# A change to a kernel

A Trainium2 kernel in raw Bass. Each change is traced through the code before it is run; then its result is given, and at the end why.

## The inputs

From the reference program:

~~~python
kernel_name = 'mk_xattn_ffn_d1_seqx_r4_b9a22c'
~~~

The reference program's inputs, by name, type and shape:

~~~text
x: float32 [4, 512, 512]
ctx_1024: float32 [4, 512, 256]
L0_xattn_Wq: float32 [512, 512]
L0_xattn_bq: float32 [512]
L0_xattn_Wk: float32 [256, 512]
L0_xattn_bk: float32 [512]
L0_xattn_Wv: float32 [256, 512]
L0_xattn_bv: float32 [512]
L0_xattn_Wkv_dca: float32 [256, 1024]
L0_xattn_bkv_dca: float32 [1024]
L0_xattn_qn_w: float32 [32]
L0_xattn_qn_b: float32 [32]
L0_xattn_kn_w: float32 [32]
L0_xattn_kn_b: float32 [32]
L0_xattn_kn_dca_w: float32 [32]
L0_xattn_kn_dca_b: float32 [32]
L0_xattn_Wo: float32 [512, 512]
L0_xattn_bo: float32 [512]
L0_ffn_lut: float32 [16]
L0_ffn_gate_idx: int32 [1376, 512]
L0_ffn_up_idx: int32 [1376, 512]
L0_ffn_down_idx: int32 [512, 1376]
~~~

## The kernel

This version passes the check below. Parts that the changes do not touch are left out, as marked.

~~~python
from contextlib import ExitStack
import concourse.bass as bass
from concourse import mybir
F32 = mybir.dt.float32
F16 = mybir.dt.float16
I32 = mybir.dt.int32
ALU = mybir.AluOpType
ACT = mybir.ActivationFunctionType
AX_X = mybir.AxisListType.X
AX_XY = mybir.AxisListType.XY
P = 128
B, S, D = 4, 512, 512
KD = 256
H, HD = 16, 32
DCA = 16
INTER = 1376
NLUT = 16
T = S // P
KQ, KC = D // P, KD // P
G = H * HD // P
# ... lines 21 to 25 left out
IT = -(-INTER // P)
LAST = INTER - (IT - 1) * P
WCOLS = 2 * KQ * INTER + IT * D
NCH = 3 * IT
NJ, NR4 = 4, 4
STAGES, EARLY = 4, 1
QK_SCALE = float(HD) ** -0.5
WS = 256.0
EPS_X, EPS_H = 1e-5, 1e-6
SQ = HD + 1
# ... lines 36 to 39 left out
def gate_up_at(which, i, it):
    return block_at(it) + (which * KQ + i) * (P if it < IT - 1 else LAST)
def down_at(it):
    return block_at(it + 1) - D
# ... lines 44 to 49 left out
PIECES = ([(kind, it, half) for it in range(IT) for kind in ("gate", "up") for half in (0, 1)]
# ... lines 51 to 83 left out
MD = B * DCA
# ... lines 85 to 88 left out
def nth(batch, per, k):
    base, ahead = batch
    return base * per + (ahead * per + k)
# ... lines 92 to 96 left out
    return max(i for i, (kind, tile) in enumerate(units_of(batch)) if kind != "q" or tile <= t) + 1
def xattn_ffn(nc, A, out):
    nc.disable_value_cache = True
    ctx = ExitStack()
    with ctx:
        def sb(name, shape, dt):
            return ctx.enter_context(nc.sbuf_tensor(name, shape, dt))
        wf_hi = sb("wf_hi", [P, WCOLS], F16)
        wf_lo = sb("wf_lo", [P, WCOLS], F16)
# ... lines 106 to 109 left out
        wo = [sb(f"wo{i}", [P, G, D], F16) for i in range(2)]
        b16 = sb("b16", [P, D], F16)
        sel = {n: sb("sel_" + n, [P, P], F16) for n in ("q", "k", "d", "o")}
# ... lines 113 to 163 left out
        xT2 = tiles16(KQ)
# ... lines 165 to 168 left out
        x2 = cut(T * D).rearrange("p (t n) -> p t n", t=T)
        a_h = at[0]
        hT = tiles16(IT)
        ln2 = [arena[:, a_h + i * D:a_h + (i + 1) * D] for i in range(T)]
# ... lines 173 to 177 left out
        sg = [cut(D) for _ in range(2)]
        aT = [[qT[i][:, g, :] for g in range(G)] for i in range(2)]
# ... lines 180 to 188 left out
        x_first = [xs[0], xs[1], x2[:, 0, :], x2[:, 1, :]]
# ... lines 190 to 198 left out
        sum_q = cut(KQ * H).rearrange("p (k h) -> p k h", k=KQ)
# ... lines 200 to 209 left out
        l_idx = [wf_lo[:, i_at + i * 2 * STEP:i_at + (i + 1) * 2 * STEP].bitcast(I32) for i in range(STAGES)]
        l_c = [wf_lo[:, c_at + i * P:c_at + (i + 1) * P].rearrange("p (q k) -> p q k", q=NJ) for i in range(2)]
        l_small = wf_lo[:, c_at + 2 * P:WCOLS].bitcast(F32)
        eye4, eye4b = l_small[:, 0:32], l_small[:, 32:64]
        lut_w, lut_l, l_j = (l_small[:, 64 + 4 * i:68 + 4 * i] for i in range(3))
        lut_h = l_small[:, 76:78].bitcast(F16)
        assert i_at >= 0
# ... lines 217 to 225 stand in the diff
        names = """wq_in0 wq_in1 wq_in2 wq_in3 wk_in wv_in wd_in wo_in bias_in ln_in bv_in lut_in idx_in0 idx_in1 idx_in2 idx_in3
            idx_16 rep_in0 rep_in1
            ident_set eye_set caug_zero ind_set selb_set sel_set pat_set pool_chain dve_chain lut_ready j_set pick_set par_set bvs_set
            wq_sum wq_cent wq_hi wq_lo wk_sum wk_cent wk_hi wk_lo wv_hi wv_lo wd_sum wd_cent wd_hi wd_lo wo_hi wo_lo
            b_sum b_cent b_hi b_lo
            sq_eps oh_set oh_used l_out
            x_in0 x_in1 x_in2 x_in3 ctx_in res_in0 res_in1 res_in2 res_in3 out_stored0 out_stored1 out_stored2 out_stored3
            cT_hi cT_lo cd_in cd_hi cd_lo kd_set vd_in
            stat1 mean1 var1 rstd1 xn1 ps1 hi1 lo1 st1 xt1 stat2 mean2 var2 rstd2 xn2 ps2 hi2 lo2 st2 xt2
            proj_done v_done v_evac sq_set hsum_set hrstd_set qn_set tr_ps tr_hi tr_lo
            S_done max_set extra_set S_exp dca_max sd_set ed_set den_set ln_set shift_set c_hi c_set aug_ps aug_set
            ST_done probs_set pv_done aT_hi aT_lo wo_done x2_set
            gate_done up_done tanh_set gate_used h_set h_hi h_lo down_done down_evac""".split() + [f"idx_out{it}" for it in range(IT)]
        s = {n: ctx.enter_context(nc.semaphore(n)) for n in names}
        heads = lambda a: a.rearrange("p (h d) -> p h d", d=HD)
        rows = lambda it: P if it < IT - 1 else LAST
# ... lines 242 to 245 left out
        def _(sp):
            def load_x(t, src, dst):
                sp.dma_start(dst, src).then_inc(s[f"x_in{t}"], 16)
            flat = A["x"].rearrange("b s n -> (b s n)")
            flat_out = out.rearrange("b s n -> (b s n)")
            tile_of = lambda a, first: a[bass.ds(first, P * D)].rearrange("(p n) -> p n", n=D)
            xaddr = lambda base, ahead, t: base * (S * D) + (ahead * (S * D) + t * (P * D))
            def load_idx(it):
                if it >= STAGES:
                    sp.wait_ge(s["idx_16"], it - STAGES + 1)
                m = rows(it)
                gate_up = A["idx"][:, 0:2 * KQ * INTER].rearrange("p (i n) -> p i n", i=2 * KQ)[:, :, it * P:it * P + m]
                down = A["idx"][:, 2 * KQ * INTER + it * D:2 * KQ * INTER + (it + 1) * D]
                dst = l_idx[it % STAGES]
                sp.dma_start(dst[:, 0:2 * KQ * m].rearrange("p (i n) -> p i n", i=2 * KQ), gate_up).then_inc(s[f"idx_in{it % STAGES}"], 16)
                sp.dma_start(dst[:, 2 * KQ * m:2 * KQ * m + D], down).then_inc(s[f"idx_in{it % STAGES}"], 16)
            def store_idx(it):
                cols = slice(block_at(it), block_at(it + 1))
                sp.wait_ge(s["idx_16"], it + 1)
                sp.dma_start(idx16[:, cols], wf_hi[:, cols]).then_inc(s[f"idx_out{it}"], 16)
                if it + STAGES < IT:
                    load_idx(it + STAGES)
            def load_rep(c):
                lo, hi = CHUNKS[c]
                if c % 3 == 0:
                    sp.wait_ge(s[f"idx_out{c // 3}"], 16)
                if c >= 2:
                    sp.wait_ge(s["oh_set"], NJ * (c - 1))
                src = idx16[:, lo:hi].rearrange("(g k) n -> k g n", g=NR4)
                for r in range(NR4):
                    dst = l_rep[c % 2][r * 32:(r + 1) * 32, 0:NR4 * (hi - lo)].rearrange("p (g n) -> p g n", g=NR4)
                    sp.dma_start(dst, src).then_inc(s[f"rep_in{c % 2}"], 16)
            by_chunk = lambda name: A[name].rearrange("(k p) n -> p k n", p=P)
            load_x(0, tile_of(flat, xaddr(0, 0, 0)), x_first[0])
            for k in range(KQ):
                sp.dma_start(st_q[:, k, :], by_chunk("Wq")[:, k, :]).then_inc(s[f"wq_in{k}"], 16)
# ... lines 282 to 285 left out
            sp.dma_start(st_kv[0].rearrange("p (k n) -> p k n", k=KC), by_chunk("Wk")).then_inc(s["wk_in"], 16)
            sp.dma_start(st_kv[1].rearrange("p (k n) -> p k n", k=KC), by_chunk("Wv")).then_inc(s["wv_in"], 16)
            sp.dma_start(ctx_first.rearrange("p (k n) -> p k n", k=KC),
                         A["ctxT"][0].rearrange("(k p) n -> p k n", p=P)).then_inc(s["ctx_in"], 16)
            sp.dma_start(st_d, by_chunk("Wkv_dca")).then_inc(s["wd_in"], 16)
# ... lines 291 to 293 left out
            for i, name in enumerate(("qn_w", "qn_b", "kn_w", "kn_b", "kn_dca_w", "kn_dca_b")):
                sp.dma_start(st_ln[:, i, :], row(name, 0, HD).to_broadcast([P, HD])).then_inc(s["ln_in"], 16)
            sp.dma_start(bvm, A["bv"]).then_inc(s["bv_in"], 16)
            sp.dma_start(bvd, A["bvd"]).then_inc(s["bv_in"], 16)
# ... lines 298 to 303 left out
            sp.wait_ge(s["wd_lo"], 1)
            sp.dma_start(st_o.rearrange("p (k n) -> p k n", k=G), by_chunk("Wo")).then_inc(s["wo_in"], 16)
            def turn(kind, t, bt):
                st, dst = (x_st, xT) if kind == 1 else (x2_st, xT2)
                sp.wait_ge(s[f"hi{kind}"], nth(bt, T, t + 1))
                sp.dma_start_transpose(dst[0][:, :, t * P:(t + 1) * P], st[0][t]).then_inc(s[f"xt{kind}"], 16)
                sp.wait_ge(s[f"st{kind}"], nth((bt[0], bt[1] - 1) if kind == 1 else bt, T, t + 1))
                sp.dma_start_transpose(dst[1][:, :, t * P:(t + 1) * P], st[1][t]).then_inc(s[f"xt{kind}"], 16)
            def dca_values(bt):
                sp.wait_ge(s["v_evac"], nth_value(bt, len(values_of(bt))))
                b = sum(bt)
                sp.dma_start(v_sb[0:DCA, 0, :], vd[b * DCA:(b + 1) * DCA, :]).then_inc(s["vd_in"], 16)
            next_x = {4: (0, 1), 21: (2,), 24: (3,)}
            turn_x = {21: 0, 24: 1, 27: 2, 30: 3}
            for c in range(2, NCH):
# ... lines 319 to 324 left out
                for t in next_x.get(c, ()):
                    if t < 2:
                        sp.wait_ge(s["ps1"], T)
# ... lines 328 to 331 left out
            def load_residual(t, src):
                sp.dma_start(x2[:, t, :], src[:, t, :]).then_inc(s[f"res_in{t}"], 16)
            sp.wait_ge(s["oh_used"], NJ * NCH)
# ... lines 335 to 337 left out
            def load_context(b, done):
                sp.wait_ge(s["pv_done"], done)
                sp.dma_start(ctx_raw.rearrange("p (k n) -> p k n", k=KC),
                             A["ctxT"][bass.ds(b, 1)].rearrange("a (k p) n -> p (a k) n", p=P)).then_inc(s["ctx_in"], 16)
            load_context(1, G * T)
            def store(f, t):
                dst = tile_of(flat_out, (xaddr(f, 0, t)))
                sp.wait_ge(s["down_evac"], (f * T + (t + 1)))
                sp.dma_start(dst, x2[:, t, :]).then_inc(s[f"out_stored{t}"], 16)
            def replace(f, t, src):
                store(f, t)
                sp.wait_ge(s[f"out_stored{t}"], f * 16 + 16)
                load_residual(t, src)
            for b in range(B - 2):
                src = [tile_of(flat, (xaddr(b, 2, t))) for t in range(T)]
                res = residual_row((b + 1))
                for t in range(T):
                    turn(2, t, (b, 0))
# ... lines 356 to 359 left out
                for t in range(T):
                    turn(1, t, (b, 2))
# ... lines 362 to 365 left out
                for t in range(2, T):
                    replace(b, t, res)
                load_context((b + 2), (b * (G * T) + 2 * G * T))
            last = residual_row(B - 1)
            for t in range(T):
                turn(2, t, (B - 2, 0))
# ... lines 372 to 381 stand in the diff
            turns = [0]
            def take_wait():
                turns[0] = turns[0] % 4 + 1
                pool.tensor_tensor(idle[:, turns[0]:turns[0] + 1], mhalf[:, 0:1], mhalf[:, 0:1], ALU.mult)
            def link(ins):
                n[0] += 1
# ... lines 388 to 398 left out
            for i in range(2):
                last = pool.memset(sqs[i][:, :, HD:SQ], EPS_H * WS * WS)
            last.then_inc(s["sq_eps"], 1)
            pool.wait_ge(s["ident_set"], 2)
            pool.tensor_tensor(eye4, ident[:, 0:32], ident[:, 32:64], ALU.add).then_inc(s["eye_set"], 1)
            link(pool.memset(sel["o"][0:64, :], 0.0))
            link(pool.memset(sel["o"][64:P, :], 1.0 / 32))
            pool.memset(caug[:, :, :, :, :, :].rearrange("p t j e w c -> p (t j e w c)"), 0.0).then_inc(s["caug_zero"], 1)
            def selectors():
                pool.wait_ge(s["selb_set"], 1)
                pick = lambda i, n: sel_b[:, i:i + 1].to_broadcast([P, n])
                pool.tensor_scalar(sel["q"][:, :], pick(0, P), 1.0 / 8, 0.0, ALU.mult, ALU.add)
                pool.tensor_scalar(sel["k"][:, :], pick(1, P), 1.0 / 8, 0.0, ALU.mult, ALU.add)
                pool.tensor_scalar(sel["d"][:, 0:MD], pick(2, MD), 1.0 / 8, 0.0, ALU.mult, ALU.add).then_inc(s["sel_set"], 1)
                link(pool.tensor_tensor(eye4b, ident[:, 64:96], ident[:, 96:128], ALU.add))
                pool.tensor_tensor(eye4, eye4, eye4b, ALU.add).then_inc(s["eye_set"], 1)
                pool.wait_ge(s["eye_set"], 2)
            def convert(it):
# ... lines 417 to 422 left out
                pool.tensor_copy(wf_hi[:, lo:hi], l_idx[it % STAGES][:, 0:hi - lo]).then_inc(s["idx_16"], 1)
            def lookup_constants():
# ... lines 425 to 430 left out
                pool.tensor_tensor(l_c[1], eyes, lut_l.unsqueeze(2).to_broadcast([P, NJ, 32]), ALU.mult).then_inc(s["lut_ready"], 1)
# ... lines 432 to 436 left out
            def split_h(f, it):
                m = rows(it)
                pool.wait_ge(s["h_set"], nth(f, IT, it + 1))
                take_wait()
                pool.tensor_scalar(hT[0][0:m, it, :], sg[it % 2][0:m, :], 1.0, 0.0, ALU.mult, ALU.add).then_inc(s["h_hi"], 1)
                pool.wait_ge(s["h_hi"], nth(f, IT, it + 1))
                pool.tensor_tensor(hT[1][0:m, it, :], sg[it % 2][0:m, :], hT[0][0:m, it, :], ALU.subtract).then_inc(s["h_lo"], 1)
            def norm(kind, t, bt):
                i = t % 2
                pool.wait_ge(s[f"var{kind}"], nth(bt, T, t + 1))
                pool.tensor_tensor(xrstd[:, kind - 1, i:i + 1], xvar[:, kind - 1, i:i + 1], mhalf[:, 0:1],
                                   ALU.pow).then_inc(s[f"rstd{kind}"], 1)
            def dca_keys(bt):
# ... lines 450 to 453 left out
                cols = slice(sum(bt) * DCA, (sum(bt) + 1) * DCA)
                for i in range(2):
                    pool.tensor_copy(kT[i][:, :, 0:DCA], kd[i][:, :, cols]).then_inc(s["kd_set"], 1)
            def tail(b):
                for t in range(T):
                    norm(2, t, b)
# ... lines 460 to 498 left out
            norm(1, 2, (0, 0))
            norm(1, 3, (0, 0))
            def prepare(slot):
                if S_ONE <= slot < S_ONE + IT - 2:
                    convert(2 + slot - S_ONE)
            core((0, 0), nothing, prepare, (0, 1), None)
            def ffn_of(f):
                def between(slot):
                    for it in range(IT):
# ... lines 508 to 510 left out
            for b in range(B - 2):
                core((b, 1), nothing, ffn_of((b, 0)), (b, 2), (b, 0))
            core((B - 1, 0), nothing, ffn_of((B - 2, 0)), None, (B - 2, 0))
            tail((B - 1, 0))
            for it in range(IT):
                split_h((B - 1, 0), it)
        @block.scalar
        def _(act):
            for half in range(2):
                for at_row, n_, name in ((0, 8, "bq"), (8, 8, "bk"), (16, 16, "bkv_dca")):
                    act.dma_start(st_b[half * 32 + at_row:half * 32 + at_row + n_, :], row(name, 0, D).to_broadcast([n_, D])).then_inc(s["bias_in"], 16)
            act.dma_start(st_b[64:P, :], row("bo", 0, D).to_broadcast([64, D])).then_inc(s["bias_in"], 16)
            def lookup_out(c):
                lo, hi = CHUNKS[c]
                act.wait_ge(s["oh_used"], NJ * (c + 1))
                if lo < i_at <= hi - 1 or (c == 0 and i_at == 0):
                    act.wait_ge(s["idx_16"], IT)
                act.activation(wf_hi[:, lo:hi], ps[:, FB, 0:hi - lo], ACT.Copy)
                act.activation(wf_lo[:, lo:hi], ps[:, FB + 1, 0:hi - lo], ACT.Copy).then_inc(s["l_out"], 1)
            def tanh(f, it):
                m = rows(it)
# ... lines 532 to 538 stand in the diff
                               ps[:, bank, :].rearrange("p (k s) -> p k s", k=KQ), ACT.Copy).then_inc(s[f"hi{kind}"], 1)
            def stage(kind, t, bt):
                act.wait_ge(s[f"xn{kind}"], nth(bt, T, t + 1))
                src, st = (xs[t % 2], x_st) if kind == 1 else (ln2[t], x2_st)
                act.activation(st[0][t], src, ACT.Copy).then_inc(s[f"hi{kind}"], 1)
            def context_hi(bt, raw):
                act.wait_ge(s["ctx_in"], nth(bt, 16, 16))
                act.activation(cT[0].rearrange("p k s -> p (k s)"), raw, ACT.Copy).then_inc(s["cT_hi"], 1)
            def square(a, u, first):
# ... lines 548 to 551 left out
                act.activation(sqs[u % 2][0:n_, :, 0:HD], heads(ps[0:n_, proj_bank(u, first), :]), ACT.Square,
                               scale=float(HD) ** -0.5).then_inc(s["sq_set"], 1)
            def core(a, between, nxt, prev):
                units, keys = units_of(a), values_of(a)
                def values(i):
                    kind, t = keys[i]
                    act.wait_ge(s["v_done"], nth_value(a, i + 1))
                    n_, dst = (MD, vd[0:MD, :]) if kind == "d" else (P, v_sb[:, t, :])
                    act.activation(dst, ps[0:n_, VB + i % 2, :], ACT.Copy, scale=1.0 / WS).then_inc(s["v_evac"], 1)
                def rescale(u):
# ... lines 562 to 565 left out
                    src = ps[:, TB + u % 2, :].rearrange("p (g s) -> p g s", g=G)
                    y = ys[u % 2].rearrange("p (g s) -> p g s", g=G)
                    lo, hi, at_, w = {"q": (0, P, t * P, 0), "k": (0 if t else DCA, P, t * P, 2), "d": (0, MD, 0, 4)}[kind]
                    dst = {"q": qT, "k": kT, "d": kd}[kind][0]
                    act.activation(y[:, :, lo:hi], src[:, :, lo:hi], ACT.Identity, scale=par[:, w:w + 1], bias=par[:, w + 1:w + 2])
                    act.activation(dst[:, :, at_ + lo:at_ + hi], src[:, :, lo:hi], ACT.Identity,
                                   scale=par[:, w:w + 1], bias=par[:, w + 1:w + 2]).then_inc(s["tr_hi"], 1)
# ... lines 573 to 594 left out
                else:
# ... lines 596 to 602 left out
                    act.activation(b16[:, :], st_b, ACT.Copy, scale=WS).then_inc(s["b_hi"], 1)
# ... lines 604 to 607 left out
                    act.activation(fl(wv[0]), st_kv[1], ACT.Copy, scale=WS).then_inc(s["wv_hi"], 1)
# ... lines 609 to 612 left out
                    act.activation(fl(wk[0]), st_kv[0], ACT.Copy, scale=WS).then_inc(s["wk_hi"], 1)
# ... lines 614 to 618 left out
                    act.activation(wd[0][:, :, :], st_d, ACT.Copy, scale=WS).then_inc(s["wd_hi"], 1)
# ... lines 620 to 640 left out
                for m in range(NS):
# ... lines 642 to 646 left out
                    for j in range(2):
# ... lines 648 to 650 left out
                        last = act.activation(sc, sc, ACT.Exp, bias=nmax[:, 0, t, h:h + 1], accum_out=den[:, 0, t, h:h + 1])
# ... lines 652 to 665 left out
                def attn_hi(g):
                    act.wait_ge(s["pv_done"], nth(a, G * T, T * (g + 1)))
                    act.activation(aT[0][g], ps[:, pv_bank(g), :], ACT.Identity, bias=bvs[:, g:g + 1]).then_inc(s["aT_hi"], 1)
                for n_ in range(G * T):
                    for p in range(2):
# ... lines 671 to 674 left out
                        bank = SC + 2 * p
                        act.activation(probs[n_ % 2][:, 2 * p:2 * p + 2, :], ps[:, bank:bank + 2, :], ACT.Exp).then_inc(s["probs_set"], 1)
# ... lines 677 to 682 left out
            def dca_exp(a, t):
                act.wait_ge(s["sd_set"], nth(a, T, t + 1))
                part = sd[:, t * H:(t + 1) * H, :].rearrange("p r k -> p (r k)")
                act.activation(part, part, ACT.Exp).then_inc(s["ed_set"], 1)
            fl = lambda a: a[:, :, :].rearrange("p k n -> p (k n)")
            def query_hi(k):
                act.wait_ge(s["wq_cent"], k + 1)
                act.activation(wq[0][:, k, :], st_q[:, k, :], ACT.Copy, scale=WS).then_inc(s["wq_hi"], 1)
            def prepare(slot):
                if slot == S_ONE + 3:
                    act.wait_ge(s["wo_in"], 16)
                    act.activation(fl(wo[0]), st_o, ACT.Copy, scale=WS).then_inc(s["wo_hi"], 1)
# ... lines 695 to 699 left out
            def ffn_of(f):
                def between(slot):
                    for it in range(IT):
# ... lines 703 to 705 left out
            for b in range(B - 2):
                core((b, 1), ffn_of((b, 0)), (b, 2), (b, 0))
            core((B - 1, 0), ffn_of((B - 2, 0)), None, (B - 2, 0))
            for t in range(T):
                turn(2, t, LB2[t])
            for it in range(IT):
                tanh((B - 1, 0), it)
        @block.vector
        def _(dve):
# ... lines 715 to 728 left out
                for q in range(NJ):
                    if c:
                        dve.wait_ge(s["oh_used"], NJ * (c - 1) + q + 1)
                    dve.tensor_scalar(l_oh[q][:, 0:n_], l_rep[c % 2][:, 0:n_], l_j[:, q:q + 1], None, ALU.is_equal)\
                       .then_inc(s["oh_set"], 1)
            def use_gate(f, it):
# ... lines 735 to 753 stand in the diff
                    dve.wait_ge(s[f"x_in{t}"], nth(bt, 16, 16))
                else:
                    dve.wait_ge(s["x2_set"], nth(bt, T, t + 1))
                if t >= 2:
                    dve.wait_ge(s[f"xn{kind}"], nth(bt, T, t - 1))
                dve.bn_stats(stat[:, kk, i, :], src).then_inc(s[f"stat{kind}"], 1)
                dve.wait_ge(s[f"stat{kind}"], nth(bt, T, t + 1))
                take_wait()
                dve.bn_aggr(mv[:, kk, i, :], stat[:, kk, i, :]).then_inc(s[f"mean{kind}"], 1)
                dve.wait_ge(s[f"mean{kind}"], nth(bt, T, t + 1))
                dve.tensor_scalar(xvar[:, kk, i:i + 1], mv[:, kk, i, 1:2], EPS_X, None, ALU.add).then_inc(s[f"var{kind}"], 1)
            def standardise(kind, t, bt, src, dst):
                i, kk = t % 2, kind - 1
                dve.wait_ge(s[f"rstd{kind}"], nth(bt, T, t + 1))
                dve.tensor_scalar(dst, src, mv[:, kk, i, 0:1], xrstd[:, kk, i:i + 1], ALU.subtract, ALU.mult)\
                   .then_inc(s[f"xn{kind}"], 1)
            def norm(kind, t, bt):
                src, dst = (xs[t % 2], xs[t % 2]) if kind == 1 else (x2[:, t, :], ln2[t])
                moments(kind, t, bt, src)
                standardise(kind, t, bt, src, dst)
            def stage(kind, t, bt):
                staged = (bt[0], bt[1] - 1) if kind == 1 else bt
                dve.wait_ge(s[f"hi{kind}"], nth(bt, T, t + 1))
                src, st = (xs[t % 2], x_st) if kind == 1 else (ln2[t], x2_st)
                dve.tensor_tensor(st[1][t], src, st[0][t], ALU.subtract).then_inc(s[f"st{kind}"], 1)
            def turn(kind, t, bt, bank):
                dve.wait_ge(s[f"hi{kind}"], nth(bt, T, t + 1))
                cols = slice(t * P, (t + 1) * P)
                x_ = xT if kind == 1 else xT2
                dve.tensor_tensor(x_[1][:, :, cols], ps[:, bank, :].rearrange("p (k s) -> p k s", k=KQ),
                                  x_[0][:, :, cols], ALU.subtract).then_inc(s[f"lo{kind}"], 1)
            def residual(t, bt):
                dve.wait_ge(s[f"res_in{t}"], nth(bt, 16, 16))
                dve.wait_ge(s["wo_done"], nth(bt, T, t + 1))
                dve.scalar_tensor_tensor(out=x2[:, t, :], in0=ps[:, VB + t % 2, :], scalar=1.0 / WS, in1=x2[:, t, :],
                                         op0=ALU.mult, op1=ALU.add).then_inc(s["x2_set"], 1)
            def context_lo(bt, raw):
                fc = lambda a_: a_.rearrange("p k s -> p (k s)")
# ... lines 792 to 800 stand in the diff
                dve.wait_ge(s["sq_set"], nth_unit(a, u + 1))
                if u >= 2:
                    dve.wait_ge(s["hrstd_set"], nth_unit(a, u - 1))
                dve.tensor_reduce(hvar[0:n_, i, :], sqs[i][0:n_], AX_X, ALU.add).then_inc(s["hsum_set"], 1)
            def normalise(a, u, first):
                n_ = MD if units_of(a)[u][0] == "d" else P
# ... lines 807 to 809 left out
                dve.tensor_tensor(heads(qn[u % 2][0:n_, :]), heads(ps[0:n_, proj_bank(u, first), :]),
                                  hrstd[0:n_, u % 2, :].unsqueeze(2).to_broadcast([n_, H, HD]), ALU.mult).then_inc(s["qn_set"], 1)
            def core(a, between, nxt, prev):
                units = units_of(a)
                def low_half(u):
                    kind, t = units[u]
                    lo, hi, at_ = {"q": (0, P, t * P), "k": (0 if t else DCA, P, t * P), "d": (0, MD, 0)}[kind]
                    dst = {"q": qT, "k": kT, "d": kd}[kind]
                    cols = slice(at_ + lo, at_ + hi)
                    dve.wait_ge(s["tr_hi"], nth_unit(a, u + 1))
                    dve.tensor_tensor(dst[1][:, :, cols], ys[u % 2].rearrange("p (g s) -> p g s", g=G)[:, :, lo:hi], dst[0][:, :, cols],
                                      ALU.subtract).then_inc(s["tr_lo"], 1)
                dca = lambda t: sd[:, t * H:(t + 1) * H, :]
                def dca_top(t):
                    if prev is None:
                        dve.wait_ge(s["extra_set"], (t + 1) * H // 2)
                    elif t < T - 1:
# ... lines 827 to 830 left out
                def dca_shift(t):
                    dve.wait_ge(s["dca_max"], nth(a, T, t + 1))
                    dve.tensor_tensor(dca(t), dca(t), nmax[:, 1, t, :].unsqueeze(2).to_broadcast([P, H, DCA]), ALU.add).then_inc(s["sd_set"], 1)
                def dca_sum(t):
                    dve.wait_ge(s["ed_set"], nth(a, T, t + 1))
                    dve.tensor_reduce(den[:, 1, t, :], dca(t), AX_X, ALU.add).then_inc(s["den_set"], 1)
# ... lines 837 to 964 left out
                for w in range(2):
                    last = dve.tensor_tensor(caug[:, :, :, 0:G, w, 0], by_row(nmax, w), by_row(den, w), ALU.subtract)
# ... lines 967 to 969 left out
                for w in range(2):
                    last = dve.tensor_tensor(caug[:, :, :, 0:G, w, 1], by_row(shift, w), caug[:, :, :, 0:G, w, 0], ALU.subtract)
# ... lines 972 to 992 left out
            for r in range(NR4):
                for q in range(NJ):
                    last = dve.memset(l_j[r * 32:(r + 1) * 32, q:q + 1], float(NJ * r + q))
# ... lines 996 to 1002 left out
            def query_sums(k):
                dve.wait_ge(s[f"wq_in{k}"], 16)
                dve.tensor_reduce(sum_q[:, k, :], heads(st_q[:, k, :]), AX_X, ALU.add).then_inc(s["wq_sum"], 1)
            def query_centre(k):
                dve.wait_ge(s["wq_sum"], k + 1)
                dve.scalar_tensor_tensor(out=heads(st_q[:, k, :]), in0=spread(sum_q[:, k, :]), scalar=-1.0 / HD, in1=heads(st_q[:, k, :]),
                                         op0=ALU.mult, op1=ALU.add).then_inc(s["wq_cent"], 1)
# ... lines 1010 to 1012 left out
            def bias_sums():
                dve.wait_ge(s["bias_in"], 16 * 7)
                dve.tensor_reduce(sum_b[0:64, :], heads(st_b[0:64, :]), AX_X, ALU.add).then_inc(s["b_sum"], 1)
            def bias_centre():
                dve.wait_ge(s["b_sum"], 1)
                dve.scalar_tensor_tensor(out=heads(st_b[0:64, :]), in0=spread(sum_b[0:64, :]), scalar=-1.0 / HD, in1=heads(st_b[0:64, :]),
                                         op0=ALU.mult, op1=ALU.add).then_inc(s["b_cent"], 1)
            def bias_low():
                dve.wait_ge(s["b_hi"], 1)
                for lo in (32, 96):
                    rows_ = slice(lo, lo + 32)
                    low(b16[rows_, :], st_b[rows_, :], b16[rows_, :]).then_inc(s["b_lo"], 1)
            key = st_kv[0].rearrange("p (h d) -> p h d", d=HD)
            def key_sums():
                dve.wait_ge(s["wk_in"], 16)
                dve.tensor_reduce(sum_k, key, AX_X, ALU.add).then_inc(s["wk_sum"], 1)
            def key_centre():
                dve.wait_ge(s["wk_sum"], 1)
                dve.scalar_tensor_tensor(out=key, in0=spread(sum_k), scalar=-1.0 / HD, in1=key, op0=ALU.mult, op1=ALU.add).then_inc(s["wk_cent"], 1)
# ... lines 1032 to 1038 left out
            def extra_sums():
                dve.wait_ge(s["wd_in"], 16)
                dve.tensor_reduce(sum_d, dk, AX_X, ALU.add).then_inc(s["wd_sum"], 1)
            def extra_centre():
                dve.wait_ge(s["wd_sum"], 1)
                for k in range(KC):
                    last = dve.scalar_tensor_tensor(out=dk[:, k], in0=spread(sum_d[:, k, :]), scalar=-1.0 / HD, in1=dk[:, k],
                                                    op0=ALU.mult, op1=ALU.add)
                last.then_inc(s["wd_cent"], 1)
# ... lines 1048 to 1054 left out
            def parameters():
                dve.wait_ge(s["ln_in"], 16 * len(PARAMS))
                dve.wait_ge(s["eye_set"], 2)
                dve.tensor_tensor(sel_ln, st_ln, eye4.unsqueeze(1).to_broadcast([P, len(PARAMS), HD]), ALU.mult).then_inc(s["pick_set"], 1)
                dve.wait_ge(s["pick_set"], 1)
                link(dve.tensor_reduce(par[:, :], sel_ln, AX_X, ALU.add))
                dve.tensor_scalar(par[:, 0:2], par[:, 0:2], QK_SCALE, None, ALU.mult).then_inc(s["par_set"], 1)
            def value_bias():
                dve.wait_ge(s["bv_in"], 32)
                dve.tensor_tensor(bvs[:, :], bvm, bvd, ALU.add).then_inc(s["bvs_set"], 1)
                dve.wait_ge(s["caug_zero"], 1)
            def prepare(slot):
                if slot in (S_SHIFT, S_SHIFT + 1):
                    dve.wait_ge(s["wo_hi"], 1)
                    for g in (0, 1) if slot == S_SHIFT else (2, 3):
                        low(wo[1][:, g, :], st_o[:, g * D:(g + 1) * D], wo[0][:, g, :]).then_inc(s["wo_lo"], 1)
# ... lines 1071 to 1073 left out
            def ffn_of(f):
                def between(slot):
                    for it in range(IT):
# ... lines 1077 to 1079 left out
                            use_up(f, it)
                    for t in range(T):
                        if EVAC_AT[t] == slot:
                            use_down(f, t)
                return between
            for b in range(B - 2):
# ... lines 1086 to 1098 stand in the diff
            def product(dst, terms, first=True, stop=True):
                todo = []
                for lhs, rhs in terms:
                    if isinstance(lhs, list):
                        todo += [(lhs[0], rhs[0]), (lhs[0], rhs[1]), (lhs[1], rhs[0])]
                    else:
                        todo.append((lhs, rhs))
                for i, (l, r) in enumerate(todo):
# ... lines 1107 to 1113 stand in the diff
                    lo, hi = DOWN_PARTS[part]
# ... lines 1115 to 1127 stand in the diff
                    if hi == IT:
                        last.then_inc(s["down_done"], 1)
                    return
# ... lines 1131 to 1146 stand in the diff
                    last.then_inc(s[done], 1)
            def look_up(c):
                lo, hi = CHUNKS[c]
                w = hi - lo
                pe.wait_ge(*((s["l_out"], c) if c else (s["lut_ready"], 1)))
                for q in range(NJ):
                    pe.wait_ge(s["oh_set"], NJ * c + q + 1)
                    for a_ in range(2):
                        for g in range(NR4):
                            last = pe.matmul(ps[g * 32:(g + 1) * 32, FB + a_, 0:w], l_c[a_][:, q, :], l_oh[q][:, g * w:(g + 1) * w],
                                             start=(q == 0), stop=(q == NJ - 1), tile_position=(0, g * 32))
                    last.then_inc(s["oh_used"], 1)
            def turn(kind, t, bt, bank, src):
                pe.wait_ge(s[f"xn{kind}"], nth(bt, T, t + 1))
                for k in range(KQ):
                    last = pe.transpose(ps[:, bank, k * P:(k + 1) * P], src[:, k * P:(k + 1) * P], ident[:, :])
                last.then_inc(s[f"ps{kind}"], 1)
            def tail(b):
                pe.wait_ge(s["aT_lo"], nth(b, G, G))
                for t in range(T):
                    if t >= 2:
                        pe.wait_ge(s["x2_set"], nth(b, T, t - 1))
# ... lines 1169 to 1174 stand in the diff
                def project(u):
                    kind, t = units[u]
                    cols = slice(t * P, (t + 1) * P)
                    bank = proj_bank(u, prev is None)
                    if bank_free[u]:
                        pe.wait_ge(s["qn_set"], nth_unit(a, bank_free[u]))
                    elif prev is not None and u >= 2:
                        if nth(prev, T, 0):
                            pe.wait_ge(s["down_evac"], nth(prev, T, 0))
                    elif prev is not None:
                        pe.wait_ge(s["aT_lo"], nth(prev, G, G - 1 + u))
                    if kind == "q":
                        pe.wait_ge(*((s["lo1"], t + 1) if prev is None else (s["xt1"], nth(a, 32 * T, 0))))
                        for i in range(KQ):
                            if prev is None and u == 0:
                                pe.wait_ge(s["wq_lo"], i + 1)
                            product(ps[:, bank, :], [(both(lambda a_: xT[a_][:, i, cols]), both(lambda a_: wq[a_][:, i, :]))], i == 0, False)
# ... lines 1192 to 1194 left out
                        product(ps[:, bank, :], [(sel["q"][:, :], b16[:, :])], False, True).then_inc(s["proj_done"], 1)
# ... lines 1196 to 1201 left out
                    if kind == "d":
# ... lines 1203 to 1205 left out
                        keys = [(both(lambda a_: cd[a_][:, i, :]), both(lambda a_: wd[a_][:, i, 0:D])) for i in range(KC)]
# ... lines 1207 to 1211 left out
                    product(ps[0:n_, bank, :], keys).then_inc(s["proj_done"], 1)
                def project_values(i_):
                    kind, t = values[i_]
                    cols = slice(t * P, (t + 1) * P)
                    if i_ >= 2:
                        pe.wait_ge(s["v_evac"], nth_value(a, i_ - 1))
                    elif prev is not None:
                        pe.wait_ge(s["x2_set"], nth(prev, T, 3 + i_))
# ... lines 1220 to 1232 left out
                    product(ps[0:MD if kind == "d" else P, VB + i_ % 2, :], vals).then_inc(s["v_done"], 1)
                def turn_heads(u):
# ... lines 1235 to 1238 left out
                    for g in range(G):
                        last = pe.transpose(ps[:, TB + u % 2, g * P:g * P + n_], qn[u % 2][0:n_, g * P:(g + 1) * P], ident[0:n_, 0:n_])
                    last.then_inc(s["tr_ps"], 1)
# ... lines 1242 to 1278 left out
                def scores(m):
                    t, g = divmod(m // 2, G)
                    cols = slice(t * P, (t + 1) * P)
# ... lines 1282 to 1287 left out
                    for k, (x_, y_) in enumerate(((0, 0), (0, 1), (1, 0))):
                        for j in range(HG):
                            last = pe.matmul(ps[:, pair_bank(m + j // 2) + j % 2, :], qT[x_][of_head(j), g, cols], kT[y_][of_head(j), g, :],
                                             start=(k == 0), stop=(k == 2))
                            if k == 2 and j % 2:
                                last.then_inc(s["S_done"], 1)
# ... lines 1294 to 1302 left out
                for t in range(T):
                    last = pe.transpose(ps16(XB)[:, t * P:(t + 1) * P], caug[:, t].rearrange("p j e w c -> p (j e w c)"), ident_h[:, :])
                last.then_inc(s["aug_ps"], 1)
                between(S_SHIFT + 1)
                def scores_t(n_):
                    g, kt = divmod(n_, T)
                    cols = slice(kt * P, (kt + 1) * P)
# ... lines 1310 to 1318 left out
                    for j in range(HG):
                        last = pe.matmul(ps[:, SC + j, :], patT[of_head(j), min(kt, 1), g, :], caugT[of_head(j), :], start=False, stop=True)
                        if j % 2:
                            last.then_inc(s["ST_done"], 1)
                def weigh_values(n_):
# ... lines 1324 to 1327 left out
                    if kt == 0 and g >= 2:
                        pe.wait_ge(s["aT_lo"], nth(a, G, g - 1))
                    for j in range(HG):
                        h = g * HG + j
                        last = pe.matmul(ps[j * HD:(j + 1) * HD, pv_bank(g), :], v_sb[:, kt, h * HD:(h + 1) * HD], probs[n_ % 2][:, j, :],
                                         start=(kt == 0), stop=(kt == T - 1), tile_position=(0, j * HD))
                    last.then_inc(s["pv_done"], 1)
# ... lines 1335 to 1341 left out
            for t in range(2):
                turn(1, t, (0, 0), LB0[t], x_first[t])
# ... lines 1344 to 1350 left out
            pe.wait_ge(s["wo_lo"], G)
            def ffn_of(f):
                def between(slot):
                    for piece in pieces_in(slot):
                        ffn(f, piece)
                return between
# ... lines 1357 to 1367 stand in the diff
    from concourse.bass_utils import run_bass_kernel_spmd
    nc = bacc.Bacc("TRN2", target_bir_lowering=False, num_devices=1)
    src = {k.replace("L0_xattn_", "").replace("L0_ffn_", ""): np.asarray(v) for k, v in inputs.items()}
    arrays, args = {}, {}
    def give(name, a):
        a = np.ascontiguousarray(a)
# ... lines 1374 to 1386 left out
    gate = src["gate_idx"].T.reshape(KQ, P, INTER).transpose(1, 0, 2).reshape(P, KQ * INTER)
    up = src["up_idx"].T.reshape(KQ, P, INTER).transpose(1, 0, 2).reshape(P, KQ * INTER)
    down = np.pad(src["down_idx"].T, ((0, IT * P - INTER), (0, 0))).reshape(IT, P, D).transpose(1, 0, 2).reshape(P, IT * D)
    give("idx", np.concatenate([gate, up, down], axis=1))
    out = nc.dram_tensor("out", (B, S, D), F32, kind="ExternalOutput").ap()
# ... lines 1392 to 1394 left out
~~~

## The check

Each version is built for the chip and then run in the instruction-level simulator with its race detector on. The run must end, and the outputs must be finite and agree with the reference within bounds. A version can fail by a data race, a semaphore race, a deadlock, NaN or inf, wrong values, a read of memory that it has not written, or a refusal by the build. The simulator fills memory that was never written with NaN and refuses most reads of bytes that still belong to an earlier tile.

## Change 1, to the kernel above

~~~diff
--- before.py
+++ after.py
@@ -217,9 +217,13 @@
         ps = ctx.enter_context(nc.psum_tensor("ps", [P, 8, 512], F32))
         SC, VB, TB, AB, FB = 0, 0, 2, 4, 6
         XB = AB + 1
-        LB2 = (TB, TB + 1, FB, FB + 1)
+        LB2 = (TB, TB + 1, TB, TB + 1)
         LB0 = (VB, VB + 1, FB + 1, FB + 1)
         ps16 = lambda bank: ps[:, bank, :].bitcast(F16)
+        final = lambda f: sum(f) == B - 1
+        ffn_bank = lambda f, it: AB if final(f) and it % 2 else FB
+        down_bank = lambda f, t: (AB, XB, FB, FB + 1)[t] if final(f) else FB + t % 2
+        HALVES = (slice(0, D // 2), slice(D // 2, D))
         pair_bank = lambda m: (VB, AB, TB)[m % 3]
         pv_bank = lambda g: (XB, AB)[g % 2]
         proj_bank = lambda u, first: AB + (BANKS_0 if first else BANKS)[u]
@@ -372,10 +376,15 @@
             dca_values((B - 1, 0))
             for t in range(T):
                 replace(B - 2, t, last)
-            for t in range(T):
+            for t in range(T - 1):
                 store(B - 1, t)
-            for t in range(T):
+            end = tile_of(flat_out, xaddr(B - 1, 0, T - 1))
+            for i, part in enumerate(HALVES):
+                sp.wait_ge(s["down_evac"], B * T + i)
+                sp.dma_start(end[:, part], x2[:, T - 1, part]).then_inc(s[f"out_stored{T - 1}"], 16)
+            for t in range(T - 1):
                 sp.wait_ge(s[f"out_stored{t}"], 16 * B)
+            sp.wait_ge(s[f"out_stored{T - 1}"], 16 * (B + 1))
         @block.gpsimd
         def _(pool):
             n = [0]
@@ -532,7 +541,7 @@
                 act.wait_ge(s["gate_done"], nth(f, IT, it + 1))
                 if it >= 2:
                     act.wait_ge(s["h_lo"], nth(f, IT, it - 1))
-                act.activation(sg[it % 2][0:m, :], ps[0:m, FB, :], ACT.Tanh, scale=0.5 / WS).then_inc(s["tanh_set"], 1)
+                act.activation(sg[it % 2][0:m, :], ps[0:m, ffn_bank(f, it), :], ACT.Tanh, scale=0.5 / WS).then_inc(s["tanh_set"], 1)
             def turn(kind, t, bank):
                 act.wait_ge(s[f"ps{kind}"], t + 1)
                 act.activation((xT if kind == 1 else xT2)[0][:, :, t * P:(t + 1) * P],
@@ -735,19 +744,24 @@
                 m = rows(it)
                 g = sg[it % 2][0:m, :]
                 dve.wait_ge(s["tanh_set"], nth(f, IT, it + 1))
-                dve.scalar_tensor_tensor(out=g, in0=g, scalar=1.0, in1=ps[0:m, FB, :], op0=ALU.add, op1=ALU.mult)\
+                dve.scalar_tensor_tensor(out=g, in0=g, scalar=1.0, in1=ps[0:m, ffn_bank(f, it), :], op0=ALU.add, op1=ALU.mult)\
                     .then_inc(s["gate_used"], 1)
             def use_up(f, it):
                 m = rows(it)
                 g = sg[it % 2][0:m, :]
                 dve.wait_ge(s["gate_used"], nth(f, IT, it + 1))
                 dve.wait_ge(s["up_done"], nth(f, IT, it + 1))
-                dve.scalar_tensor_tensor(out=g, in0=g, scalar=0.5 / (WS * WS), in1=ps[0:m, FB + 1, :], op0=ALU.mult,
+                dve.scalar_tensor_tensor(out=g, in0=g, scalar=0.5 / (WS * WS), in1=ps[0:m, ffn_bank(f, it) + 1, :], op0=ALU.mult,
                                          op1=ALU.mult).then_inc(s["h_set"], 1)
             def use_down(f, t):
                 dve.wait_ge(s["down_done"], nth(f, T, t + 1))
-                dve.scalar_tensor_tensor(out=x2[:, t, :], in0=ps[:, FB + t % 2, :], scalar=1.0 / WS, in1=x2[:, t, :],
+                dve.scalar_tensor_tensor(out=x2[:, t, :], in0=ps[:, down_bank(f, t), :], scalar=1.0 / WS, in1=x2[:, t, :],
                                          op0=ALU.mult, op1=ALU.add).then_inc(s["down_evac"], 1)
+            def use_last_down(f):
+                for i, part in enumerate(HALVES):
+                    dve.wait_ge(s["down_done"], nth(f, T, T + i))
+                    dve.scalar_tensor_tensor(out=x2[:, T - 1, part], in0=ps[:, down_bank(f, T - 1), part], scalar=1.0 / WS,
+                                             in1=x2[:, T - 1, part], op0=ALU.mult, op1=ALU.add).then_inc(s["down_evac"], 1)
             def moments(kind, t, bt, src):
                 i, kk = t % 2, kind - 1
                 if kind == 1:
@@ -792,9 +806,23 @@
                 dve.wait_ge(s["cT_hi"], nth(bt, 1, 1))
                 dve.tensor_tensor(fc(cT[1]), raw, fc(cT[0]), ALU.subtract).then_inc(s["cT_lo"], 1)
             def tail(b):
-                for t in range(T):
-                    residual(t, b)
-                    norm(2, t, b)
+                rows_of = lambda t: x2[:, t, :]
+                residual(0, b)
+                moments(2, 0, b, rows_of(0))
+                standardise(2, 0, b, rows_of(0), ln2[0])
+                residual(1, b)
+                moments(2, 1, b, rows_of(1))
+                residual(2, b)
+                standardise(2, 1, b, rows_of(1), ln2[1])
+                moments(2, 2, b, rows_of(2))
+                turn(2, 0, b, LB2[0])
+                turn(2, 1, b, LB2[1])
+                standardise(2, 2, b, rows_of(2), ln2[2])
+                residual(3, b)
+                moments(2, 3, b, rows_of(3))
+                turn(2, 2, b, LB2[2])
+                standardise(2, 3, b, rows_of(3), ln2[3])
+                turn(2, 3, b, LB2[3])
             def variance(a, u):
                 i = u % 2
                 n_ = MD if units_of(a)[u][0] == "d" else P
@@ -1086,13 +1114,12 @@
                 core((b, 1), ffn_of((b, 0)), (b, 2), (b, 0))
             core((B - 1, 0), ffn_of((B - 2, 0)), None, (B - 2, 0))
             tail((B - 1, 0))
-            for t in range(T):
-                turn(2, t, (B - 1, 0), LB2[t])
             for it in range(IT):
                 use_gate((B - 1, 0), it)
                 use_up((B - 1, 0), it)
-            for t in range(T):
+            for t in range(T - 1):
                 use_down((B - 1, 0), t)
+            use_last_down((B - 1, 0))
         @block.tensor
         def _(pe):
             pe.wait_ge(s["ident_set"], 3)
@@ -1107,7 +1134,7 @@
                     last = pe.matmul(dst, l, r, start=(first and i == 0), stop=(stop and i == len(todo) - 1))
                 return last
             both = lambda f: [f(0), f(1)]
-            def ffn(f, piece, last_batch=False):
+            def ffn(f, piece):
                 wf = (wf_hi, wf_lo)
                 kind, a, part = piece
                 if kind == "down":
@@ -1115,13 +1142,15 @@
                     if a == 0:
                         pe.wait_ge(s["h_lo"], nth(f, IT, hi))
                     if part == 0:
-                        if a == 0:
+                        if final(f):
+                            pe.wait_ge(s["h_set" if a % 2 else "gate_used"], nth(f, IT, IT - (a < 2)))
+                        elif a == 0:
                             pe.wait_ge(s["gate_used"], nth(f, IT, IT))
                         elif a == 1:
                             pe.wait_ge(s["h_set"], nth(f, IT, IT))
                         else:
                             pe.wait_ge(s["down_evac"], nth(f, T, a - 1))
-                    last = product(ps[:, FB + a % 2, :],
+                    last = product(ps[:, down_bank(f, a), :],
                                    [(both(lambda a_: hT[a_][0:rows(i), i, a * P:(a + 1) * P]),
                                      both(lambda a_: wf[a_][0:rows(i), down_at(i):down_at(i) + D])) for i in range(lo, hi)],
                                    lo == 0, hi == IT)
@@ -1131,16 +1160,13 @@
                 m = rows(a)
                 o, used, done = (0, "gate_used", "gate_done") if kind == "gate" else (1, "h_set", "up_done")
                 if a == 0 and kind == "gate" and part == 0:
-                    if last_batch:
-                        pe.wait_ge(s["lo2"], T)
-                    else:
-                        pe.wait_ge(s["xt2"], nth(f, 32 * T, 32 * T))
+                    pe.wait_ge(s["xt2"], nth(f, 32 * T, 32 * T))
                 if part == 0:
                     if a:
-                        pe.wait_ge(s[used], nth(f, IT, a))
-                    elif not last_batch:
+                        pe.wait_ge(s[used], nth(f, IT, a - 1 if final(f) else a))
+                    else:
                         pe.wait_ge(s["qn_set"], nth_unit((f[0], f[1] + 1), 3 + o))
-                last = product(ps[0:m, FB + o, :],
+                last = product(ps[0:m, ffn_bank(f, a) + o, :],
                                [(both(lambda a_: wf[a_][:, gate_up_at(o, i, a):gate_up_at(o, i, a) + m]),
                                  both(lambda a_: xT2[a_][:, i, :])) for i in range(2 * part, 2 * part + 2)], part == 0, part == 1)
                 if part:
@@ -1169,6 +1195,36 @@
                     product(ps[:, VB + t % 2, :],
                             [(both(lambda a_: aT[a_][g][:, t * P:(t + 1) * P]), both(lambda a_: wo[a_][:, g, :])) for g in range(G)]
                             + [(sel["o"][:, :], b16[:, :])]).then_inc(s["wo_done"], 1)
+            def last_out(f, t):
+                cols = slice(t * P, (t + 1) * P)
+                head_rows = lambda g: (both(lambda a_: aT[a_][g][:, cols]), both(lambda a_: wo[a_][:, g, :]))
+                dst = ps[:, VB + t % 2, :]
+                if t >= 2:
+                    pe.wait_ge(s["x2_set"], nth(f, T, t - 1))
+                elif t == 0:
+                    pe.wait_ge(s["aT_lo"], nth(f, G, G - 1))
+                product(dst, [(sel["o"][:, :], b16[:, :])] + [head_rows(g) for g in range(G - 1)], True, False)
+                if t == 0:
+                    pe.wait_ge(s["aT_lo"], nth(f, G, G))
+                product(dst, [head_rows(G - 1)], False, True).then_inc(s["wo_done"], 1)
+            def last_half(f, kind, it, half):
+                o, done = (0, "gate_done") if kind == "gate" else (1, "up_done")
+                if kind == "gate" and it == 0:
+                    pe.wait_ge(s["lo2"], T // 2 * (half + 1))
+                m, cols = rows(it), HALVES[half]
+                wf = (wf_hi, wf_lo)
+                last = product(ps[0:m, ffn_bank(f, it) + o, cols],
+                               [(both(lambda a_: wf[a_][:, gate_up_at(o, i, it):gate_up_at(o, i, it) + m]),
+                                 both(lambda a_: xT2[a_][:, i, cols])) for i in range(KQ)])
+                if half:
+                    last.then_inc(s[done], 1)
+            def last_down(f):
+                wf = (wf_hi, wf_lo)
+                pe.wait_ge(s["h_set"], nth(f, IT, IT))
+                for cols in HALVES:
+                    product(ps[:, down_bank(f, T - 1), cols],
+                            [(both(lambda a_: hT[a_][0:rows(i), i, (T - 1) * P:T * P]),
+                              both(lambda a_: wf[a_][0:rows(i), down_at(i):down_at(i) + D][:, cols])) for i in range(IT)]).then_inc(s["down_done"], 1)
             def core(a, between, nxt, prev):
                 units, values = units_of(a), values_of(a)
                 bank_free = BANK_FREE_0 if prev is None else BANK_FREE
@@ -1357,11 +1413,30 @@
             for b in range(B - 2):
                 core((b, 1), ffn_of((b, 0)), (b, 2), (b, 0))
             core((B - 1, 0), ffn_of((B - 2, 0)), None, (B - 2, 0))
-            tail((B - 1, 0))
-            for t in range(T):
-                turn(2, t, (B - 1, 0), LB2[t], ln2[t])
-            for piece in PIECES:
-                ffn((B - 1, 0), piece, True)
+            end = (B - 1, 0)
+            def turn_last(t):
+                if t >= 2:
+                    pe.wait_ge(s["lo2"], t - 1)
+                turn(2, t, end, LB2[t], ln2[t])
+            last_out(end, 0)
+            last_out(end, 1)
+            last_out(end, 2)
+            turn_last(0)
+            turn_last(1)
+            last_out(end, 3)
+            turn_last(2)
+            last_half(end, "gate", 0, 0)
+            last_half(end, "up", 0, 0)
+            turn_last(3)
+            last_half(end, "gate", 1, 0)
+            last_half(end, "up", 1, 0)
+            for it in range(2):
+                last_half(end, "gate", it, 1)
+                last_half(end, "up", it, 1)
+            for kind, a, part in PIECES:
+                if kind != "down" and a >= 2 or kind == "down" and a < T - 1:
+                    ffn(end, (kind, a, part))
+            last_down(end)
 def kernel(**inputs):
     import numpy as np
     import concourse.bacc as bacc
~~~

### Trace

1. Hunks in the diff's order.
   - Constants: `LB2` moves from banks (2,3,6,7) to (2,3,2,3). New are `final`, `ffn_bank` (4 for odd `it` of the final batch, else 6), `down_bank` ((4,5,6,7) in the final batch) and `HALVES` (0:256, 256:512).
   - sp: the last output tile is stored as two halves; `down_evac` is waited at 16 and 17, and `out_stored3` at 80.
   - act: tanh reads `ffn_bank`.
   - dve: `use_gate`, `use_up` and `use_down` follow the bank functions. `use_last_down` reads `ps[:, 7, part]` in two halves.
   - dve `tail`: residual, moments, standardise and turn are interleaved.
   - dve end: the turn loop goes, and three `use_down` plus `use_last_down` stand there.
   - pe `ffn`: the final-batch waits and banks change; `last_batch` goes.
   - pe: new `last_out`, `last_half` and `last_down`.
   - pe end: a new issue order.

2. `last_out` on banks 0 and 1. `last_out(end, 0)` waits `aT_lo >= 12+3 = 15`, one short of the old wait. Could ACT still read bank 0 through the last `Exp` of `probs`? `weigh_values(15)` uses `probs[1]`, so PE must have its probabilities before it. That function's own waits are among the left-out lines; the printed `pv_done` then `aT_hi` chain rests on them. PE runs matmuls in program order, so the write to bank 0 follows that dependency. Head group 3 is multiplied only after `aT_lo >= 16`. Group 0 opens with `sel["o"]` and start, and the last head stops it. `last_out(2)` waits `x2_set >= 13` (residual 0 has read bank 0) and `last_out(3)` waits 14. Closed by those two waits.

3. Does the new DVE order cycle with PE, ACT and Pool?
   - `residual(0)` needs `wo_done` 13. `standardise(0)` needs Pool's `rstd2` 13, which follows `var2` 13.
   - `residual(1)` needs 14. `residual(2)` needs 15, and PE issues that before any turn, after `x2_set` 13.
   - `standardise(1)` gives `xn2` 14. PE turns 0 and 1 need `xn2` 13 and 14, ACT gives `hi2` 13 and 14, and the DVE turns give `lo2` 1 and 2.
   - PE `last_out(3)` needs `x2_set` 14, already given. `residual(3)` needs its `wo_done` 16.
   - PE `turn_last(2)` needs `lo2` 1 and `xn2` 15; `standardise(2)` precedes `residual(3)`.
   - PE's first halves need `lo2` 2. `turn_last(3)` needs `lo2` 2 and `xn2` 16, and `standardise(3)` comes before the DVE's turn 3.

   No cycle: each DVE wait is met by PE work ahead of PE's next DVE wait.

4. Slot reuse in `moments`: `moments(2,2)` reuses slot 0 and waits `xn2` 13, after `standardise(0)` read it. `moments(2,3)` reuses slot 1 and waits `xn2` 14. Pool writes `xrstd` slot 0 again only after `var2` 15, which is later still. Closed by `if t >= 2`.

5. Banks 2 and 3 are turned twice. Turn 2 overwrites bank 2 after `lo2 >= 1`; the DVE turn that raised it waited on `hi2`, so ACT and DVE have both read. Turn 3 waits `lo2 >= 2`. `lo2` is raised only by DVE turns; earlier batches use `st2` for kind 2, so absolute counts fit. Closed.

6. `ln2` starts at `a_h`, where `hT` begins. Can Pool's `split_h` overwrite `ln2[3]` early? `h_set` for tile 0 needs `gate_done` and `up_done` from the second halves, issued by PE after `turn_last(3)`. Closed.

7. The half products for tiles 0 and 1. First halves write columns 0:256 of banks 6, 7, 4 and 5. Banks 4 and 5 were the attention banks; `aT_lo >= 16` has been met. Banks 6 and 7 held the previous down products; their readers precede `lo2` 2 on DVE. Gate half 0 reads `xT2[:, i, 0:256]`, tokens of turns 0 and 1 (`lo2 >= 2`); half 1 waits `lo2 >= 4`. The second half's start clears the bank's bits, but the Trainium skill (PSUM) says data stays, and the first group is already complete. `gate_done` and `up_done` rise only `if half:`, so no engine reads the bank between halves. Closed.

8. Tiles 2 to 10. Tile 2 waits `gate_used >= 33+1` and tile 10 waits `33+9`; these are the readers of tiles 0 and 8, the same bank. The up waits on `h_set` match. Tanh uses the same `ffn_bank`. For down tiles: a=0 on bank 4 waits `gate_used` 33+10, tile 9 being the last odd one. a=1 on bank 5 waits `h_set` 33+10. a=2 on bank 6 waits `gate_used` 33+11. a=3 on bank 7 waits `h_set` 33+11. All closed. Part 0 and `h_lo` waits remain for a=0, whose last part covers hT for the rest.

9. The last down tile. PE: `for cols in HALVES: product(ps[:, down_bank(f, T - 1), cols], ...).then_inc(s["down_done"], 1)`. `down_bank` is 7 for both halves. Down tiles 0 to 2 bring `down_done` to 12+3 = 15; half 0 makes 16 and half 1 makes 17. DVE: `dve.wait_ge(s["down_done"], nth(f, T, T + i))`, that is 16, then reads `ps[:, 7, 0:256]`. Counts agree. What holds PE back from half 1 while this read runs? Between the two products no `wait_ge` stands. PE proceeds with 11 x 3 = 33 matmuls of 256 columns into `ps[:, 7, 256:512]`, on all 128 partitions. DVE's read of columns 0:256 becomes ready the moment half 0 completes, unless DVE is delayed by the earlier `use_down` calls.

10. Are disjoint columns enough? The Trainium skill (PSUM) states that a TensorE write and a VectorE read on one bank and quadrant at once collide, disjoint columns included. 512 fp32 is exactly one 2 KiB bank, so both halves lie in bank 7 and in all four quadrants. The read of half 0 and the write of half 1 have no order between them in either direction. This suspicion does not close. By contrast, step 7 avoided it by signalling only after the second half.

11. The stores. `down_evac` reaches 15 after three tiles, then 16 and 17; `B * T + i` is 16 and 17. Each half store reads only the part just evacuated. `out_stored3` ends at 64 + 16 = 80 = `16 * (B + 1)`, both DMAs complete. No intermediate threshold is taken on the shared pair. Closed. DVE's second half writes `x2` columns 256:512 while the first store reads 0:256; these are disjoint SBUF bytes.

12. Weighing: counts, bank rotation and order hold, and the values would be right by byte accounting. The one open fault is bank 7 in `last_down` against `use_last_down`. It is unordered on every schedule, and with 33 matmuls still to issue overlap is nearly sure. The forecast is a PSUM bank conflict, reported as a data race. The doubt is whether the detector works by bank or by byte.

Verdict before the run: it fails with a data race (chance of passing: 24 in 100).

### Result

The version failed with a data race.

~~~text
PsumBankConflict: PSUM bank conflict (core 0): DVE READ(ps) and the earlier PE WRITE(ps) both use PSUM bank 7, partitions 0-31, and nothing orders them: the earlier instruction is PE instruction #5573 and engine DVE is only synchronized with PE instructions through #5553.
Prior Instruction I-10691 :  PE Matmult out=[dt.float32@ps_set+3840:[[4096, 128], [1, 256]]] in=[dt.float16@wf_lo_set+10496:[[16640, 128], [1, 256]], dt.float16@arena_set+41920:[[52224, 128], [1, 128]]] start_tensor_calc=False stop_tensor_calc=False tile_size=(128, 128) tile_position=(0, 0) 
Current Instruction I-4424 : DVE TensorScalarPtr wait:S[down_done]>=16 out=[dt.float32@arena_set+18720:[[26112, 128], [1, 256]]] in=[dt.float32@ps_set+3584:[[4096, 128], [1, 256]], 0.00390625, dt.float32@arena_set+18720:[[26112, 128], [1, 256]]] op0=AluOpType.mult reverse0=False op1=AluOpType.add reverse1=False apply_transpose=False is_tensor_scalar_addr=False is_scalar_tensor_tensor=True is_tensor_tensor_scan=False negate_second_output=False  update:S[down_evac]++1
~~~

## Trying a fix

Steps 9 and 10 found it. Message: DVE waits `down_done` at 16 and reads `ps_set+3584` (bank 7, columns 0:256); PE writes `ps_set+3840` (columns 256:512), #5573 against synchronized #5553, so half 1's 20th matmul. Half 1 needs a different bank, already released by its readers.

~~~diff
--- before.py
+++ after.py
@@ -224,4 +224,5 @@
         ffn_bank = lambda f, it: AB if final(f) and it % 2 else FB
         down_bank = lambda f, t: (AB, XB, FB, FB + 1)[t] if final(f) else FB + t % 2
+        half_bank = lambda i: (FB + 1, TB)[i]
         HALVES = (slice(0, D // 2), slice(D // 2, D))
         pair_bank = lambda m: (VB, AB, TB)[m % 3]
@@ -761,5 +762,5 @@
                 for i, part in enumerate(HALVES):
                     dve.wait_ge(s["down_done"], nth(f, T, T + i))
-                    dve.scalar_tensor_tensor(out=x2[:, T - 1, part], in0=ps[:, down_bank(f, T - 1), part], scalar=1.0 / WS,
+                    dve.scalar_tensor_tensor(out=x2[:, T - 1, part], in0=ps[:, half_bank(i), part], scalar=1.0 / WS,
                                              in1=x2[:, T - 1, part], op0=ALU.mult, op1=ALU.add).then_inc(s["down_evac"], 1)
             def moments(kind, t, bt, src):
@@ -1222,6 +1223,6 @@
                 wf = (wf_hi, wf_lo)
                 pe.wait_ge(s["h_set"], nth(f, IT, IT))
-                for cols in HALVES:
-                    product(ps[:, down_bank(f, T - 1), cols],
+                for half, cols in enumerate(HALVES):
+                    product(ps[:, half_bank(half), cols],
                             [(both(lambda a_: hT[a_][0:rows(i), i, (T - 1) * P:T * P]),
                               both(lambda a_: wf[a_][0:rows(i), down_at(i):down_at(i) + D][:, cols])) for i in range(IT)]).then_inc(s["down_done"], 1)
~~~

Half 1 now fills bank 2 while DVE reads half 0 in bank 7. Bank 2's last readers are ACT and DVE in turn 2; the DVE turn follows `hi2`, and PE has waited `lo2` at 4. No other bank changes and every count stays, including `down_done` 16 and 17. The remaining risk is a fault that this conflict hid, in the two final stores or the values, which the trace closed. Chance of passing: 91 in 100.

The patched version passed the check.

The run confirms that the check finds no conflict or further fault with the second half in bank 2; the patched version was not run on a chip. The patch cures the fault and adds no wait, so the read of half 0 may still overlap the second product. A different bank was one choice and not a need: a PE wait for `down_evac` at 16 between the halves would also order the two accesses, at the price of that overlap. It gives up no part of the change. `down_bank` keeps an entry for the final tile 3 that nothing uses any more. The printed lines show no other place to mend.

## Why change 1 failed

The deciding rule is that two engines must be ordered by bank and quadrant, not by column; the Trainium skill's PSUM page states it. In the passing kernel `down_done` rose only after a whole tile, the next tile used the other bank of `FB + t % 2`, and reuse of a bank waited for its reader.

A chip would be harmed where the accesses overlap: the page measured a TensorE write against a VectorE read at disjoint columns raising `PSUM_COLLISION`. This kernel on a chip: not run.

The trace in hindsight. The forecast was right. Steps 9 and 10 decided it, and they hold. Step 2 leaned on left-out waits in `weigh_values`, and step 7 on left-out reads behind `aT_lo`. Step 5 checked only the reuse of banks 2 and 3 between turns, not their earlier attention readers. The doubt in step 12, whether the detector works "by bank or by byte", is settled: by bank, since the reported columns are disjoint. The patched version keeps the rest of the new order, and its run met no fault in what steps 2 to 8 and 11 closed.

To carry over. When one PSUM tile is split so that the first part is read while the second is still computed, check that the parts lie in different banks or different quadrants, or that the second write waits for the first read. Disjoint columns of one bank and quadrant give no protection between TensorE and VectorE.
